# A change to a kernel

A Trainium2 kernel in raw Bass. Each change is traced through the code before it is run; then its result is given, and at the end why.

## The inputs

From the reference program:

~~~python
kernel_name = 'mk_lm_tower_d1_tok_ids768_r4_43e9fb'
~~~

The reference program's inputs, by name, type and shape:

~~~text
x: int32 [64, 128]
L0_tok_weight: float32 [50257, 192]
L0_attn_gate1: float32 []
L0_attn_in_proj_w: float32 [1030, 192]
L0_attn_conv_w: float32 [640, 4]
L0_attn_conv_b: float32 [640]
L0_attn_dt_bias: float32 [6]
L0_attn_A_log: float32 [6]
L0_attn_D: float32 [6]
L0_attn_norm_w: float32 [384]
L0_attn_out_proj_w: float32 [192, 384]
L0_ffn_Wsc: float32 [192, 4]
L0_ffn_bsc: float32 [4]
L0_ffn_W1c: float32 [4, 192, 768]
L0_ffn_b1c: float32 [4, 768]
L0_ffn_W2c: float32 [4, 768, 192]
L0_ffn_b2c: float32 [4, 192]
L0_ffn_Wsu: float32 [192, 4]
L0_ffn_bsu: float32 [4]
L0_ffn_W1u: float32 [4, 192, 768]
L0_ffn_b1u: float32 [4, 768]
L0_ffn_W2u: float32 [4, 768, 192]
L0_ffn_b2u: float32 [4, 192]
~~~

## The kernel

This version passes the check below. Parts that the changes do not touch are left out, as marked.

~~~python
from contextlib import ExitStack
import concourse.bass as bass
from concourse import mybir
F32 = mybir.dt.float32
I32 = mybir.dt.int32
BF16 = mybir.dt.bfloat16
ALU = mybir.AluOpType
ACT = mybir.ActivationFunctionType
AX = mybir.AxisListType
ds = bass.ds
P = 128
SEQS, L = 64, 128
NT = SEQS * L
D = 192
DB = D - P
GS = 4
NG = SEQS // GS
GL = GS * L
INNER, STATE, TAPS, HD = 384, 128, 4, 64
HEADS = INNER // HD
XBC = INNER + 2 * STATE
XT, ZT = XBC // P, INNER // P
# ... lines 23 to 26 left out
NE = 4
# ... lines 28 to 32 left out
UT = 2
TL = UT * P
TT = tuple((n // TL + NE + 1) // 2 for n in (NT, NT - CAP))
# ... lines 36 to 41 stand in the diff
EARLY = 8
FIRST = 2
LISTING = FIRST + SEARCH + 2
LIST_V = (4, 4)
LIST_T = SEQS // sum(LIST_V)
CREDIT = 1
# ... lines 48 to 50 left out
KNOWN_ROWS = GL * (2 * KNOWN - 1)
SW = 32
MAGIC = 12582912.0
# ... lines 54 to 63 stand in the diff
def wait_apart(eng, sem, value, marks):
    if not (isinstance(value, int) and value <= 0):
        eng.wait_ge(sem, value)
        if not isinstance(value, int):
            eng.sem_inc(marks, 1)
class Chain:
    def __init__(self, eng, sem, turn, steps):
        self.eng, self.sem, self.base, self.steps, self.n = eng, sem, turn * steps, steps, 0
    def __call__(self, ins, marks=None):
        self.n += 1
        ins.then_inc(self.sem, 1)
        if marks is None:
            self.eng.wait_ge(self.sem, self.base + self.n)
        else:
            wait_apart(self.eng, self.sem, self.base + self.n, marks)
    def end(self):
        assert self.n == self.steps, (self.n, self.steps)
# ... lines 81 to 88 left out
    return 0 if g < 0 else g // 2 + 1 + (g == NG - 1)
def listed(p, n):
# ... lines 91 to 97 stand in the diff
    for t in range(turns):
        body(t, *groups(t))
def build(nc, A, out):
    with ExitStack() as ctx:
        def sb(name, shape, dt=F32, c=ctx):
            return c.enter_context(nc.sbuf_tensor(name, shape, dt))
        def sem(name):
            return ctx.enter_context(nc.semaphore(name))
        def bank(name):
            return ctx.enter_context(nc.psum_tensor(name, [P, 512], F32))
        hr_dram = nc.dram_tensor("hr_dram", [NT + P, 2 * D], F32, kind="Internal").ap()
        list_c = nc.dram_tensor("list_c", [NLIST, LINE], I32, kind="Internal").ap()
        list_u = nc.dram_tensor("list_u", [NLIST, LINE], I32, kind="Internal").ap()
        out_rows = out.rearrange("b l c -> (b l) c")
        ident = sb("ident", [P, P])
        ones = sb("ones", [P, P])
# ... lines 114 to 120 stand in the diff
        xids = sb("xids", [P, SEQS], I32)
        w4 = sb("w4", [P, NE])
# ... lines 123 to 136 left out
        iota = sb("iota", [1, 2 * TT[0] + 2])
        base_e = sb("base_e", [1, NE])
# ... lines 139 to 143 left out
        xn = sb("xn", [P, GS, D], c=a)
        xt_a, xt_b = sb("xt_a", [P, 2, GL], c=a), sb("xt_b", [P, 2, GL], c=a)
# ... lines 146 to 149 left out
        mix = sb("mix", [P, 2, HEADS, P], c=a)
        cbm = sb("cbm", [P, P], c=a)
        xd = sb("xd", [P, 2, INNER], c=a)
        wo = sb("wo", [P, ZT, D], c=a)
# ... lines 154 to 160 stand in the diff
        hx = sb("hx", [P, 4, GS, D], c=a)
        q1 = sb("q1", [P, 3, GS], c=a)
        st1, mv1 = sb("st1", [P, GS, 6], c=a), sb("mv1", [P, GS, 2], c=a)
        rstd1, more1, shift1, minus1, var1 = (sb(n, [P, 2, GS], c=a) for n in ("rstd1", "more1", "shift1", "minus1", "var1"))
        dab, dtu = (sb(n, [P, 2, GS, HEADS], c=a) for n in ("dab", "dtu"))
        sd = sb("sd", [P, 2, GS, SIDE], c=a)
# ... lines 167 to 169 left out
        seg_c = sb("seg_c", [P, 2, 7], c=a)
        ybuf = sb("ybuf", [P, 2, ZT, GL], c=a)
        ysq = sb("ysq", [P, ZT, GL], c=a)
        rs = sb("rs", [P, GS], c=a)
# ... lines 174 to 180 stand in the diff
        dst = sb("dst", [P, 2 * GS, NE], c=a)
        dest = sb("dest", [P, 2 * GS], c=a)
# ... lines 183 to 203 left out
        tp, mm0, mm1, sg0, sg1, cx, yb, misc = (bank(n) for n in ("tp", "mm0", "mm1", "sg0", "sg1", "cx", "yb", "misc"))
# ... lines 205 to 208 left out
        PFC, OUTC = 0, 128
        s_ids, s_wa, s_wc, s_wu, s_fill = sem("token_ids"), sem("weights_a"), sem("weights_c"), sem("weights_u"), sem("lists_filled")
        s_clear = sem("fill_values")
        s_const, s_prep, s_pe_, s_sig = sem("constants"), sem("prepared"), sem("exp_a_log"), sem("exp_gate")
        s_idx, s_q, s_rd = sem("gather_index"), sem("quant_scale"), sem("rounded")
        s_gath = [sem(f"gathered{p}") for p in range(2)]
        s_vr = sem("var1_s")
        s_ve, s_rstd, s_rs1, s_xn, s_hx = sem("stats1"), sem("rstd1_s"), sem("norm1_s"), sem("xn_s"), sem("hx_s")
        s_tr1, s_xt = sem("transposed1"), sem("xt_s")
        s_mm, s_ci, s_cv, s_xbc, s_z = sem("projected"), sem("conv_started"), sem("conv_done"), sem("xbc_s"), sem("z_s")
        s_zc = sem("z_copied")
        s_nr2 = sem("norm2_s")
        s_dab, s_u, s_dt = sem("dt_abs"), sem("dt_exp"), sem("dt_s")
        s_side, s_sdc, s_sdt = sem("side_products"), sem("side_copied"), sem("side_transposed")
        s_ct, s_rows, s_sg, s_e, s_cx, s_xd, s_m, s_yp, s_yd, s_y2 = (sem(n) for n in (
# ... lines 224 to 231 stand in the diff
        ch = {n: sem(f"chain_{n}") for n in STEPS}
        s_cmp, s_cnt, s_tab, s_slot = sem("compared"), sem("counted"), sem("tiles_listed"), sem("slots_found")
        s_su = [sem(f"listed_u{p}") for p in range(2)]
        s_dts, s_free = sem("dt_values"), sem("stage_a_done")
        s_early = sem("early_units_listed")
        marks_dve, marks_pe, marks_pool, marks_act, marks_sp = (
            sem(f"marks_{n}") for n in ("dve", "pe", "pool", "act", "sp"))
# ... lines 239 to 245 stand in the diff
            "unit_rest", "tile_out"))
        f_id, f_is, f_g, f_og, f_s = ([sem(f"{n}{v}") for v in range(2)] for n in (
# ... lines 248 to 265 left out
        def load_biases(eng, to, names, done):
            for dst_, name in zip(to, names):
                eng.dma_start(dst_[:, :], A[name]).then_inc(done, 16)
# ... lines 269 to 277 left out
        def experts_sp(sp, store):
# ... lines 279 to 287 left out
            def load_ids(to, m, i, v, done):
                row = sp.value_load(turn_of[m][0:1, 0, ds(2 * i + v, 1)], min_val=0, max_val=NLIST - TL)
                rows = (list_c, list_u)[m][ds(row, TL), :].rearrange("(p t) o -> p t o", t=UT)
                sp.dma_start(to[:, v, :, :], rows).then_inc(done, 16)
            before = [0]
            def body(m, i, v, turn_):
                wait_apart(sp, f_g[v], 16 * UT * turn_, marks_sp)
                load_ids(ids, m, i, v, f_id[v])
                if not (isinstance(turn_, int) and turn_ < 1):
                    wait_apart(sp, f_s[v], 16 * UT * (turn_ - 1), marks_sp)
                    bm, bi, bv = unit_back(m, i, v, before[0], 2)
                    load_ids(ids_s, bm, bi, bv, f_is[v])
# ... lines 300 to 320 left out
        def _(sp):
            sp.dma_start(xids[:, :], A["x_t"]).then_inc(s_ids, 16)
            for dst_, src in (
                (win_a[:, :], A["w_in"][0:P, :]), (win_b[0:DB, :], A["w_in"][P:D, :]), (win_b[DB:P, :], A["w_in"][P:D, :]),
                (cw[:, :, :], A["conv_w"].rearrange("(m p) k -> p m k", p=P)),
                (cb[:, :], A["conv_b"]),
                (nega[:, :], A["a_log"]), (dskip[:, :], A["d_skip"]),
                (nw[:, :], A["norm_w"]), (gate[:, :], A["gate"]),
# ... lines 329 to 335 stand in the diff
                sp.dma_start(dst_, src).then_inc(s_wa, 16)
            sp.wait_ge(s_clear, 1)
            sp.dma_start(hr_dram[NT:NT + P, :], zrow[:, :]).then_inc(s_fill, 16)
            sp.wait_ge(s_xn, 1)
# ... lines 340 to 342 left out
            def emptied(list_, half):
                rows = slice(half * (P // 2), (half + 1) * (P // 2))
# ... lines 345 to 350 left out
            def body(t, g1, g2, g3, g4, g5):
                if g5 is not None:
                    sp.wait_ge(s_xn2, g5 + 1)
                    if g2 is not None:
                        sp.wait_ge(s_ci, XT * g2 + 5)
                    sp.dma_start(hr_by_seq[:, GS * g5:GS * (g5 + 1), :], hr[:, g5 % 2, :, :]).then_inc(s_st[g5 % 2], 16)
# ... lines 357 to 359 left out
        def _(pool):
            chain = [0]
            def link(ins):
                chain[0] += 1
# ... lines 364 to 369 stand in the diff
                nc.gpsimd.affine_select(out=t_[:, :], in_=ones[:, :], compare_op=ALU.is_ge, fill=0.0, base=off,
                                        pattern=[[pat, P]], channel_multiplier=mul)
            link(nc.gpsimd.affine_select(out=ident[:, :], in_=ones[:, :], compare_op=ALU.is_equal, fill=0.0, base=0,
# ... lines 373 to 379 stand in the diff
            pool.wait_ge(s_ids, 16)
            def gather(g):
# ... lines 382 to 385 left out
                for j in range(GS):
                    nc.gpsimd.indirect_dma_start(
                        out=gath[:, p, j, :], out_offset=None, in_=A["table"][:, :],
                        in_offset=bass.IndirectOffsetOnAxis(ap=gidx[:, p, j:j + 1], axis=0)).then_inc(s_gath[p], 16)
            def norm1(g):
                p, norm_link = g % 2, Chain(pool, ch["norm"], g, STEPS["norm"])
# ... lines 392 to 395 left out
                nc.gpsimd.tensor_scalar(var1[:, p, :], var1[:, p, :], LNEPS, None, ALU.add).then_inc(s_vr, 1)
                pool.wait_ge(s_vr, g + 1)
                norm_link(nc.gpsimd.tensor_tensor(more1[:, p, :], var1[:, p, :], neghalf[:, :], ALU.pow))
                nc.gpsimd.tensor_tensor(rstd1[:, p, :], more1[:, p, :], q1[:, 1, :], ALU.mult).then_inc(s_rstd, 1)
# ... lines 400 to 405 stand in the diff
                        return
                    p, js = g3 % 2, slice(j * L, (j + 1) * L)
                    if j == 0:
                        pool.wait_ge(s_z, g3 + 1)
# ... lines 410 to 420 stand in the diff
                    pool.wait_ge(s_ve2, g4 + 1)
# ... lines 422 to 427 stand in the diff
                        return
                    b, first = of
# ... lines 430 to 432 left out
                    pool.wait_ge(s_dest, CREDIT + b + 1)
                    for j in range(n) if part is None else range(part * n // 2, (part + 1) * n // 2):
                        nc.gpsimd.indirect_dma_start(
# ... lines 436 to 442 stand in the diff
                    pool.wait_ge(s_mm, (XT + ZT) * NG)
                    for v in range(2):
                        gather_unit(0, 0, v, 0)
# ... lines 446 to 451 stand in the diff
                    list_tokens()
                    return
                gate_y(0)
                list_tokens(0)
                rms()
# ... lines 457 to 462 stand in the diff
                gate_y(3)
                if t + 1 < NG:
                    norm1(t + 1)
            def list_dropped(i, p, n):
                c0 = i * sum(LIST_V) + p * LIST_V[0]
# ... lines 468 to 473 left out
            def gather_unit(m, i, v, turn_):
# ... lines 475 to 479 left out
                rows = hr_dram[0:KNOWN_ROWS, :] if isinstance(unit, int) and unit < EARLY else hr_dram[:, :]
                for t in range(UT):
                    nc.gpsimd.indirect_dma_start(
                        out=xg[:, v, t, :], out_offset=None, in_=rows,
                        in_offset=bass.IndirectOffsetOnAxis(ap=ids[:, v, t, 0:1], axis=0)).then_inc(f_g[v], 16)
# ... lines 485 to 512 left out
            nc.gpsimd.iota(tok[:, :, :], pattern=[[L, SEQS], [0, LINE]], base=0, channel_multiplier=1)
            nc.gpsimd.memset(zrow[:, :], 0.0)
            norm1(0)
# ... lines 516 to 529 stand in the diff
            turn(0, 3, 3, unit_body)
            for p in range(2):
                wait_apart(pool, s_st[p], CREDIT + 16 * (NG // 2), marks_pool)
# ... lines 533 to 563 left out
        def _(act):
# ... lines 565 to 573 left out
            def body(t, g1, g2, g3, g4, g5):
# ... lines 575 to 617 left out
                def normed():
# ... lines 619 to 625 left out
                    last.then_inc(s_xn, 1)
                def with_rest():
                    if g1 is None:
                        return
                    wait(act, s_h1, 2 * (g1 - 3))
# ... lines 631 to 634 left out
                def normed2():
# ... lines 636 to 638 left out
                    act.wait_ge(s_nr2, g5 + 1)
# ... lines 640 to 642 left out
                    last.then_inc(s_xn2, 1)
                def squares():
                    if g4 is None:
                        return
# ... lines 647 to 666 stand in the diff
                        return
                    act.wait_ge(s_side, n + 1)
                    wait(act, s_sdt, n)
                    nc.scalar.activation(side_s[:, :], tp[:, 0:P], ACT.Identity, bias=side_c[:, 0:1],
                                         scale=side_c[:, 1:2]).then_inc(s_sdc, 1)
# ... lines 672 to 676 left out
                def exp_logits():
                    if batch(g5) is None:
                        return
                    b, first = batch(g5)
                    n = GS * (g5 + 1 - first)
                    act.wait_ge(s_d, CREDIT + b + 1)
# ... lines 683 to 697 stand in the diff
                    return
                decays(0)
                start(0)
                start(1)
# ... lines 702 to 711 stand in the diff
                start(4)
                exp_steps()
# ... lines 714 to 725 stand in the diff
            def copy_x(unit):
                act.wait_ge(f_t, unit + 1)
                nc.scalar.copy(fx_a[:, :], tp[:, 0:TL])
# ... lines 729 to 732 left out
            act.wait_ge(s_wa, n_wa)
# ... lines 734 to 747 left out
            def unit_body(m, i, v, turn_):
                unit = 2 * turn_ + v
                if not (isinstance(unit, int) and unit < 1):
                    gelus(*unit_back(m, i, v, before[0], 1), unit - 1)
# ... lines 752 to 775 stand in the diff
            act.wait_ge(s_tab, 1)
            act.wait_ge(s_free, 1)
            for p in range(2):
                act.wait_ge(s_st[p], CREDIT + 16 * (NG // 2))
# ... lines 780 to 791 left out
        def _(pe):
# ... lines 793 to 799 stand in the diff
                    nc.tensor.transpose(tp[:, t * P:(t + 1) * P], xg[:, v, t, D:D + P], ident[:, :])
                    last = nc.tensor.transpose(tp[0:DB, TL + t * P:TL + (t + 1) * P], xg[:, v, t, D + P:2 * D], ident[:, :])
                last.then_inc(f_t, 1)
            def body(t, g1, g2, g3, g4, g5):
                def cap(v):
                    return min(v, NG)
# ... lines 806 to 815 left out
                def step_sums():
# ... lines 817 to 820 left out
                    mmul(sg1[:, HPB * P:(HPB + 1) * P], drep[:, :], le[:, :], start=True, stop=True).then_inc(s_ct, 1)
# ... lines 822 to 831 left out
                def y(j):
# ... lines 833 to 836 left out
                    for h in range(HEADS):
                        r = (h % 2) * HD
                        last = mmul(yb[r:r + HD, (h // 2) * P:(h // 2 + 1) * P], xd[:, j % 2, h * HD:(h + 1) * HD],
                                    mix[:, j % 2, h, :], start=True, stop=True)
                    last.then_inc(s_yp, 1)
                def side():
# ... lines 843 to 856 stand in the diff
                                        start=(n == 0), stop=(n == len(parts) - 1))
                    last.then_inc(s_side, 1)
                def side_back():
                    n = side_turns(t)
                    if n is None:
                        return
                    pe.wait_ge(s_sdc, n + 1)
                    wait(pe, s_sd, n)
                    wait(pe, s_h1, 2 * cap(t - 3))
                    if t >= 5:
                        pe.wait_ge(s_dest, CREDIT + batches(t - 5))
                    nc.tensor.transpose(misc[:, 0:P], side_s[:, :], ident[:, :]).then_inc(s_sdt, 1)
                def project(m):
# ... lines 870 to 872 left out
                    if m < 2:
                        pe.wait_ge(s_xt, 2 * g2 + 1 + m)
                    if m < 2:
                        wait(pe, s_zc, ZT * (g2 - 1) + m + 2)
                    elif g2 == 0:
                        wait(pe, s_cv, m - 5)
                    elif m - 2 < XT:
                        pe.wait_ge(s_cv, XT * g2 + m - 1)
                    else:
                        pe.wait_ge(s_zc, ZT * g2 + m - 1 - XT)
                    column = lambda m_: INNER + m_ * P if m_ < XT else (m_ - XT) * P
                    mmul(tile_bank(g2, m)[:, :], win_a[:, column(m):column(m) + P], xt_a[:, p, :], start=True, stop=False)
                    if m % 2 == 1:
                        for n in range(2):
                            r, c0 = slice(n * DB, (n + 1) * DB), column(m - 1 + n)
                            mmul(tile_bank(g2, m - 1 + n)[:, :], win_b[r, c0:c0 + P], xt_b[r, p, :], start=False, stop=True).then_inc(s_mm, 1)
                def out_product(q):
                    if g4 is None:
                        return
                    wait(pe, s_h1, 2 * g4 + q)
                    if q == 0:
                        pe.wait_ge(s_sd, side_turns(t) + 1)
                    for j in range(2):
                        for c in range(ZT):
                            last = mmul(misc[:, OUTC + j * D:OUTC + (j + 1) * D],
# ... lines 898 to 925 stand in the diff
                        return
                    b, first = of
                    n = GS * (g + 1 - first)
                    pe.wait_ge(s_oh, CREDIT + b + 1)
                    wait(pe, s_dest, CREDIT + b)
                    wait(pe, s_h1, 2 * cap(t - 3 if t <= LAST_SSD else t - 2))
# ... lines 932 to 937 left out
                    for j in range(n - 1):
                        mmul(misc[:, PFC + (j + 1) * NE:PFC + n * NE], ones[:, :],
                             oh[:, j, 0, :].unsqueeze(1).broadcast_to([P, n - 1 - j, NE]), start=False, stop=False)
# ... lines 941 to 947 stand in the diff
                    seg(1)
                    prefixes()
                    cbx(1)
# ... lines 951 to 960 stand in the diff
                    transpose_x(0, 0)
                    out_product(0)
# ... lines 963 to 971 left out
                prefixes()
# ... lines 973 to 981 stand in the diff
                project(4)
                cbx(2)
# ... lines 984 to 996 stand in the diff
            pipeline(body)
# ... lines 998 to 1025 left out
            def count(n):
                pe.wait_ge(s_cmp, n + 1)
                mmul(misc[:, 0:NC], ones_b[:, :], cnt_a[:, :], start=True, stop=False)
                mmul(misc[:, 0:NC], lt_b[:, :], cnt_b[:, :], start=False, stop=True).then_inc(s_cnt, 1)
# ... lines 1030 to 1050 left out
            pe.wait_ge(s_wc, n_w)
            pe.wait_ge(s_early, 1)
# ... lines 1053 to 1061 stand in the diff
            side_back()
            out_product(0)
# ... lines 1064 to 1066 left out
            pe.wait_ge(s_yd, GS * NG)
            unit_out(0, 0, 0, 0, nothing)
# ... lines 1069 to 1081 stand in the diff
            turn(0, FIRST + 1, FIRST + 1, searching)
            pe.wait_ge(s_tab, 1)
# ... lines 1084 to 1091 left out
            end = 2 * (before[0] + n)
# ... lines 1093 to 1096 left out
        def _(dve):
            v = nc.vector
            ts, tt, stt = v.tensor_scalar, v.tensor_tensor, v.scalar_tensor_tensor
# ... lines 1100 to 1125 left out
            def clip(g):
# ... lines 1127 to 1138 left out
            for c in range(ZT):
                ts(wo[:, c, :], wo[:, c, :], nw[:, c:c + 1], gate[:, 0:1], ALU.mult, ALU.mult)
# ... lines 1141 to 1146 stand in the diff
                b5, first5 = batch(g5) or (None, None)
                n5 = 0 if b5 is None else GS * (g5 + 1 - first5)
                slot = (t + 1) % 2
# ... lines 1150 to 1153 left out
                def side_read():
                    n = side_turns(t)
                    if n is None:
                        return
# ... lines 1158 to 1163 stand in the diff
                    if g2 is None:
                        return
                    stt(out=dab[:, g2 % 2, :, :], in0=sd[:, slot, :, DTR:DTR + HEADS], scalar=-1.0,
                        in1=sd[:, slot, :, DTR:DTR + HEADS],
                        op0=ALU.mult, op1=ALU.max).then_inc(s_dab, 1)
                def softplus():
# ... lines 1170 to 1187 left out
                    for jj in range(2):
                        for rep in range(2):
                            to = drep[:, :].rearrange("p (q b r) -> p q b r", q=2, b=2)
# ... lines 1191 to 1196 left out
                def conv(m):
# ... lines 1198 to 1201 left out
                    src = tile_bank(g2, m)[:, :].rearrange("p (j t) -> p j t", j=GS)
# ... lines 1203 to 1235 left out
                def residual(q):
# ... lines 1237 to 1239 left out
                    if q == 0:
                        dve.wait_ge(s_rs, g4 + 1)
                        dve.wait_ge(s_hx, g4 + 1)
                        wait(dve, s_st[p], CREDIT + 16 * (g4 // 2))
                    dve.wait_ge(s_o, 2 * g4 + q + 1)
# ... lines 1245 to 1249 left out
                def stats2():
                    if g4 is None:
                        return
                    dve.wait_ge(s_h1, 2 * g4 + 2)
                    wait(dve, s_xn2, g4)
                    norm_stats(lambda j: hr[:, g4 % 2, j, 0:D], st2, mv2, minus2[:, :], var2[:, :],
                               chains["h1"]).then_inc(s_ve2, 1)
                    chains["h1"].end()
                def logits():
                    if b5 is None:
# ... lines 1260 to 1268 stand in the diff
                    link.end()
                def pick():
# ... lines 1271 to 1273 left out
                    at = slice(GS * first5, GS * (g5 + 1))
                    dve.wait_ge(s_el, CREDIT + b5 + 1)
                    wait(dve, s_dest, CREDIT + b5)
# ... lines 1277 to 1282 left out
                    v.tensor_reduce(more[:, :], oh[:, 0:n5, 0, :].rearrange("p j e -> p e j"), AX.X, ALU.add).then_inc(s_oh, 1)
# ... lines 1284 to 1288 left out
                def places():
# ... lines 1290 to 1350 left out
                stats2()
                y(3)
                if t + 1 < NG:
# ... lines 1354 to 1359 stand in the diff
            nf = [0]
            def step_on(ins):
# ... lines 1362 to 1364 left out
            def turn_table(m, counts):
# ... lines 1366 to 1379 left out
                at = slice(EARLY if m == 0 else 0, 2 * TT[m] + 2)
# ... lines 1381 to 1533 left out
            side_read, logits, residual, stats2, pick, places = body(NG + 2, *groups(NG + 2))
# ... lines 1535 to 1540 left out
            pick()
            unit_weights(0, 1, 0, 2)
            finish_tiles(0, 0)
# ... lines 1544 to 1551 stand in the diff
            rest(0, 1, 1, 1)
            unit_weights(0, FIRST, 0, 4)
            places()
            dve.wait_ge(s_dest, CREDIT + BATCHES)
            dve.sem_inc(s_free, 1)
# ... lines 1557 to 1585 left out
            finish_tiles(0, before[0] + n - 1)
# ... lines 1587 to 1593 stand in the diff
    import numpy as np
    import concourse.bacc as bacc
    from concourse.bass_utils import run_bass_kernel_spmd as run
    def rows(v):
        return np.broadcast_to(np.asarray(v).reshape(1, -1), (P, np.asarray(v).size))
    def zeros(shape):
        return np.zeros(shape, np.float32)
    def columns(*parts):
        return np.concatenate([block for _, block in parts], axis=1)
# ... lines 1603 to 1608 left out
        return (np.concatenate([scale, bias], axis=1) * used[:, None]).astype(np.float32)
    def by_part(b):
        return np.asarray(b).reshape(NE * FC, P).T
    a = {
        "x_t": np.asarray(x).T, "table": L0_tok_weight, "w_in": np.asarray(L0_attn_in_proj_w).T, "conv_w": L0_attn_conv_w,
# ... lines 1614 to 1625 stand in the diff
        "seg_c": sum_rows(),
        "w4": np.broadcast_to(np.arange(NE, 0, -1, dtype=np.float32), (P, NE)),
        "iota": np.arange(2 * TT[0] + 2, dtype=np.float32).reshape(1, 2 * TT[0] + 2),
# ... lines 1629 to 1642 left out
~~~

## The check

Each version is built for the chip and then run in the instruction-level simulator with its race detector on. The run must end, and the outputs must be finite and agree with the reference within bounds. A version can fail by a data race, a semaphore race, a deadlock, NaN or inf, wrong values, a read of memory that it has not written, or a refusal by the build. The simulator fills memory that was never written with NaN and refuses most reads of bytes that still belong to an earlier tile.

## Change 1, to the kernel above

~~~diff
--- before.py
+++ after.py
@@ -36,6 +36,8 @@
 LEAST = (NT // (2 * TL), 1)
 BITS = 28
 R8, MSR, DTR = 0, 2 * NE, 2 * NE + 1
+XR = DTR + HEADS
+RING = 8
 RANKS = 4
 PER = 3
 SEARCH = BITS // (2 * PER)
@@ -54,10 +56,10 @@
 QMAX, QEPS, LNEPS = 127.0, 1e-8, 1e-5
 NO_SLOT = 40000.0
 HPB = HEADS // 2
-SIDE = DTR + HEADS
+SIDE = XR + 2 * NE
 SERIES = (2.0, 0.666663159, 0.400248537, 0.279614188, 0.281746573)
 ROWS = 32
-STEPS = dict(norm=3, quant=2, clip=3, tap=10, soft=9, ssd=4, h1=2, pick1=1, pick2=6, place=2, find=6)
+STEPS = dict(norm=5, quant=2, clip=3, tap=10, soft=9, ssd=4, h1=2, pick1=1, pick2=6, place=2, find=6, route=4)
 def wait(eng, sem, value):
     if not (isinstance(value, int) and value <= 0):
         eng.wait_ge(sem, value)
@@ -91,7 +93,7 @@
     groups = [1] + [2] * (NG // 2 - 1) + [1]
     return 16 * GS * sum(groups[p:n:2])
 def side_turns(t):
-    return t - 1 if t >= 1 else None
+    return t - 1 if 1 <= t <= NG + 2 else None
 def groups(t):
     return (t - k if 0 <= t - k < NG else None for k in range(5))
 def pipeline(body, turns=LAST_SSD + 1):
@@ -114,7 +116,7 @@
         le = sb("le", [P, P])
         lt = sb("lt", [P, P])
         gt = sb("gt", [P, P])
-        neghalf, magic = sb("neghalf", [P, GS]), sb("magic", [P, 1])
+        neghalf, half, magic = sb("neghalf", [P, GS]), sb("half", [P, GS]), sb("magic", [P, 1])
         fill = sb("fill", [P, NLIST // P * LINE // 2], I32)
         zrow = sb("zrow", [P, 2 * D])
         tok = sb("tok", [P, SEQS, LINE], I32)
@@ -154,7 +156,10 @@
         nw, dskip = sb("nw", [P, ZT], c=a), sb("dskip", [P, ZT], c=a)
         nega = sb("nega", [P, HEADS], c=a)
         gate = sb("gate", [P, 1], c=a)
-        wr_a, wr_b = sb("wr_a", [P, SW], c=a), sb("wr_b", [DB, SW], c=a)
+        wr_a, wr_b = sb("wr_a", [P, 2 * NE], c=a), sb("wr_b", [DB, 2 * NE], c=a)
+        b_route, wy = sb("b_route", [P, 2 * NE], c=a), sb("wy", [P, ZT, SW], c=a)
+        lgt, yw = sb("lgt", [P, RING, GS, 2 * NE], c=a), sb("yw", [P, GS, 2 * NE], c=a)
+        al = sb("al", [P, 2, GS], c=a)
         wd_a, wd_b, wq = sb("wd_a", [P, SW], c=a), sb("wd_b", [DB, SW], c=a), sb("wq", [P, SW], c=a)
         side_c, side_s = sb("side_c", [P, 2], c=a), sb("side_s", [P, P], c=a)
         gidx = sb("gidx", [P, 2, GS], I32, c=a)
@@ -174,7 +179,6 @@
         hr = sb("hr", [P, 2, GS, 2 * D], c=a)
         st2, mv2 = sb("st2", [P, GS, 6], c=a), sb("mv2", [P, GS, 2], c=a)
         rstd2, shift2, minus2, var2 = (sb(n, [P, GS], c=a) for n in ("rstd2", "shift2", "minus2", "var2"))
-        x2t_a, x2t_b = sb("x2t_a", [P, GL], c=a), sb("x2t_b", [DB, GL], c=a)
         dl, el, pk = (sb(n, [P, 2 * GS, 2, NE], c=a) for n in ("dl", "el", "pk"))
         oh = sb("oh", [P, 2 * GS, 2, NE], c=a)
         m8, e8, s8 = (sb(n, [P, 2 * GS, 2], c=a) for n in ("m8", "e8", "s8"))
@@ -224,8 +228,8 @@
             "step_sums", "step_sum_rows", "seg_sums", "decays", "cb_and_x", "xd_s", "mixed", "y_product", "y_read", "y_gated"))
         s_sq, s_sd, s_rs, s_o, s_h1, s_ve2, s_rstd2, s_xn2 = (sem(n) for n in (
             "y_squared", "side_values", "rms", "out_product", "h1_s", "stats2", "rstd2_s", "xn2_s"))
-        s_tr2, s_x2t, s_d, s_el, s_oh, s_pf, s_dest = (sem(n) for n in (
-            "transposed2", "x2t_s", "logits", "router_exp", "one_hot", "prefixes", "dest_s"))
+        s_d, s_el, s_oh, s_pf, s_dest = (sem(n) for n in (
+            "logits", "router_exp", "one_hot", "prefixes", "dest_s"))
         s_st = [sem(f"stored{p}") for p in range(2)]
         s_sc = [sem(f"listed{p}") for p in range(2)]
         c_pool = sem("pool_chain")
@@ -239,7 +243,10 @@
         c_setup, c_find = sem("chain_setup"), sem("chain_lists")
         block = ctx.enter_context(nc.Block())
         hr_by_seq = hr_dram[0:NT, :].rearrange("(b l) c -> l b c", l=L)
-        n_wa = 16 * 20
+        s_mean, s_wot, s_wots, s_fused, s_wy = (sem(n) for n in (
+            "route_means", "w_out_transposed", "w_out_turned", "route_fused", "route_weights"))
+        s_xw, s_lg = sem("route_from_x"), sem("route_values")
+        n_wa = 16 * 21
         n_w = 16 * (2 + 4 * NE)
         f_w, f_t, f_x, f_m1, f_ge, f_m2, f_r, f_o = (sem(n) for n in (
             "unit_weights", "unit_transposed", "unit_x", "unit_hidden_product", "unit_gelu", "tile_out_product",
@@ -329,7 +336,7 @@
                 (wo[:, :, :], A["w_out"].rearrange("(m p) n -> p m n", p=P)),
                 (wr_a[:, :], A["w_route"][0:P, :]), (wr_b[:, :], A["w_route"][P:D, :]),
                 (wd_a[:, :], A["w_dt"][0:P, :]), (wd_b[:, :], A["w_dt"][P:D, :]),
-                (wq[:, :], A["w_sq"]), (side_c[:, :], A["side_c"]),
+                (wq[:, :], A["w_sq"]), (side_c[:, :], A["side_c"]), (b_route[:, :], A["b_route"]),
                 (seg_c[:, :, :], A["seg_c"].rearrange("p (k n) -> p k n", k=2)),
                 (w4[:, :], A["w4"]), (iota[:, :], A["iota"]), (base_e[:, :], A["base_e"]),
             ):
@@ -364,6 +371,7 @@
                 ins.then_inc(c_pool, 1)
                 pool.wait_ge(c_pool, chain[0])
             nc.gpsimd.memset(neghalf[:, :], -0.5)
+            nc.gpsimd.memset(half[:, :], 0.5)
             nc.gpsimd.memset(magic[:, :], MAGIC)
             link(nc.gpsimd.memset(ones[:, :], 1.0))
             for t_, off, mul, pat in ((le, 0, -1, 1), (lt, -1, -1, 1), (gt, -1, 1, -1)):
@@ -373,7 +381,7 @@
                                          pattern=[[-1, P]], channel_multiplier=1))
             for e in range(NE):
                 last = nc.gpsimd.memset(acc[:, e:e + 1], float(e * LIST // P))
-            for s_ in (s_oh, s_el, s_dest, s_x2t, s_d, *s_st):
+            for s_ in (s_oh, s_el, s_dest, s_d, *s_st):
                 pool.sem_inc(s_, CREDIT)
             last.then_inc(s_const, 1)
             pool.wait_ge(s_const, 1)
@@ -400,6 +408,9 @@
                 pool.wait_ge(s_rstd, g + 1)
                 nc.gpsimd.tensor_tensor(more1[:, p, :], rstd1[:, p, :], q1[:, 1, :], ALU.add)
                 nc.gpsimd.tensor_tensor(shift1[:, p, :], minus1[:, p, :], rstd1[:, p, :], ALU.mult).then_inc(s_rs1, 1)
+                norm_link(nc.gpsimd.tensor_tensor(al[:, p, :], var1[:, p, :], half[:, :], ALU.pow))
+                norm_link(nc.gpsimd.tensor_scalar(al[:, p, :], al[:, p, :], 1.0, None, ALU.add))
+                norm_link.end()
             def body(t, g1, g2, g3, g4, g5):
                 def gate_y(j):
                     if g3 is None:
@@ -410,11 +421,38 @@
                         pool.wait_ge(s_zc, ZT * (g3 + 1))
                     pool.wait_ge(s_yd, GS * g3 + j + 1)
                     nc.gpsimd.tensor_tensor(ybuf[:, p, :, js], ybuf[:, p, :, js], zs[:, p, :, js], ALU.mult).then_inc(s_y2, 1)
+                slot = (t + 1) % 2
+                route_link = None if g4 is None else Chain(pool, ch["route"], g4, STEPS["route"])
+                def by_row(t_):
+                    return t_.unsqueeze(2).broadcast_to([P, GS, 2 * NE])
+                def route_x():
+                    if g2 is None:
+                        return
+                    pool.wait_ge(s_sd, side_turns(t) + 1)
+                    nc.gpsimd.tensor_tensor(lgt[:, (g2 + 1) % RING, :, :], sd[:, slot, :, XR:XR + 2 * NE],
+                                            by_row(al[:, g2 % 2, :]), ALU.mult).then_inc(s_xw, 1)
                 def rms():
                     if g4 is None:
                         return
                     pool.wait_ge(s_sd, side_turns(t) + 1)
-                    nc.gpsimd.tensor_tensor(rs[:, :], sd[:, (t + 1) % 2, :, MSR], neghalf[:, :], ALU.pow).then_inc(s_rs, 1)
+                    nc.gpsimd.tensor_tensor(rs[:, :], sd[:, slot, :, MSR], neghalf[:, :], ALU.pow).then_inc(s_rs, 1)
+                def route_y():
+                    if g4 is None:
+                        return
+                    to = lgt[:, (g4 + 1) % RING, :, :]
+                    pool.wait_ge(s_rs, g4 + 1)
+                    route_link(nc.gpsimd.tensor_tensor(yw[:, :, :], sd[:, slot, :, R8:R8 + 2 * NE], by_row(rs[:, :]), ALU.mult))
+                    pool.wait_ge(s_xw, g4 + 1)
+                    route_link(nc.gpsimd.tensor_tensor(yw[:, :, :], yw[:, :, :], to, ALU.add))
+                def route():
+                    if g4 is None:
+                        return
+                    to = lgt[:, (g4 + 1) % RING, :, :]
+                    route_link(nc.gpsimd.tensor_tensor(yw[:, :, :], yw[:, :, :], by_row(rstd2[:, :]), ALU.mult))
+                    route_link(nc.gpsimd.tensor_tensor(to, yw[:, :, :], b_route[:, :].unsqueeze(1).broadcast_to([P, GS, 2 * NE]),
+                                                       ALU.add))
+                    route_link.end()
+                    pool.sem_inc(s_lg, 1)
                 def norm2():
                     if g4 is None:
                         return
@@ -422,6 +460,7 @@
                     nc.gpsimd.tensor_tensor(rstd2[:, :], var2[:, :], neghalf[:, :], ALU.pow).then_inc(s_rstd2, 1)
                     pool.wait_ge(s_rstd2, g4 + 1)
                     nc.gpsimd.tensor_tensor(shift2[:, :], minus2[:, :], rstd2[:, :], ALU.mult).then_inc(s_nr2, 1)
+                    route()
                 def list_tokens(part=None):
                     of, g = listed_turn(t)
                     if of is None:
@@ -436,7 +475,7 @@
                             out=list_c[:, :], out_offset=bass.IndirectOffsetOnAxis(ap=desti[:, p, j:j + 1], axis=0),
                             in_=tok[:, GS * first + j, :], in_offset=None).then_inc(s_sc[p], 16)
                 if t > LAST_SSD:
-                    return rms, norm2, list_tokens
+                    return rms, route_y, norm2, list_tokens
                 if t == LAST_SSD:
                     for p in range(2):
                         pool.wait_ge(s_st[p], CREDIT + 16 * (KNOWN - p))
@@ -446,6 +485,7 @@
                     gate_y(0)
                     gate_y(1)
                     rms()
+                    route_y()
                     gate_y(2)
                     gate_y(3)
                     norm2()
@@ -457,6 +497,8 @@
                 gate_y(1)
                 if t + 2 < NG:
                     gather(t + 2)
+                route_x()
+                route_y()
                 gate_y(2)
                 norm2()
                 list_tokens(1)
@@ -516,14 +558,15 @@
             nc.gpsimd.memset(fill[:, :], DUMMY).then_inc(s_clear, 1)
             pool.wait_ge(s_clear, 1)
             pipeline(body)
-            rms, norm2, list_tokens = body(NG + 2, *groups(NG + 2))
+            rms, route_y, norm2, list_tokens = body(NG + 2, *groups(NG + 2))
             rms()
+            route_y()
             unit_body(0, 1, 0, 1)
             norm2()
             gather_unit(0, 1, 1, 1)
             list_tokens()
             scatter_unit(0, 0)
-            rms, norm2, list_tokens = body(NG + 3, *groups(NG + 3))
+            _, _, _, list_tokens = body(NG + 3, *groups(NG + 3))
             unit_body(0, 2, 0, 2)
             list_tokens()
             unit_body(0, 2, 1, 2)
@@ -647,20 +690,15 @@
                     act.wait_ge(s_y2, GS * (g4 + 1))
                     wait(act, s_side, side_turns(t))
                     nc.scalar.activation(ysq[:, :, :], ybuf[:, g4 % 2, :, :], ACT.Square).then_inc(s_sq, 1)
-                def from_tp(g, k, half):
+                def from_tp(half):
                     rows = (P, DB)[half]
-                    if g is None:
-                        return
-                    if k == 2:
-                        act.wait_ge(s_tr2, 2 * g + half + 1)
-                        wait(act, s_side, side_turns(t))
-                        nc.scalar.copy((x2t_a, x2t_b)[half][:, :], tp[0:rows, :]).then_inc(s_x2t, 1)
-                    else:
-                        act.wait_ge(s_tr1, 2 * g + half + 1)
-                        wait(act, s_mm, (XT + ZT) * (g - 1))
-                        for r in ((0,), (0, DB))[half]:
-                            last = nc.scalar.copy((xt_a, xt_b)[half][r:r + rows, g % 2, :], tp[0:rows, :])
-                        last.then_inc(s_xt, 1)
+                    if g1 is None:
+                        return
+                    act.wait_ge(s_tr1, 2 * g1 + half + 1)
+                    wait(act, s_mm, (XT + ZT) * (g1 - 1))
+                    for r in ((0,), (0, DB))[half]:
+                        last = nc.scalar.copy((xt_a, xt_b)[half][r:r + rows, g1 % 2, :], tp[0:rows, :])
+                    last.then_inc(s_xt, 1)
                 def copy_side():
                     n = side_turns(t)
                     if n is None:
@@ -683,15 +721,13 @@
                     wait(act, s_oh, CREDIT + b)
                     nc.scalar.activation(el[:, 0:n, :, :], dl[:, 0:n, :, :], ACT.Exp).then_inc(s_el, 1)
                 if t > LAST_SSD:
-                    return normed2, squares, from_tp, copy_side, exp_logits
+                    return normed2, squares, copy_side, exp_logits
                 if t == LAST_SSD:
                     decays(0)
                     decays(1)
                     normed2()
                     squares()
-                    from_tp(g5, 2, 0)
                     decays(2)
-                    from_tp(g5, 2, 1)
                     decays(3)
                     copy_side()
                     copy_x(0)
@@ -702,10 +738,8 @@
                 decays(1)
                 normed2()
                 squares()
-                from_tp(g5, 2, 0)
                 start(2)
                 start(3)
-                from_tp(g5, 2, 1)
                 decays(2)
                 normed()
                 copy_side()
@@ -714,12 +748,12 @@
                 start(5)
                 exp_logits()
                 with_rest()
-                from_tp(g1, 1, 0)
+                from_tp(0)
                 decays(3)
                 silus()
                 if t + 1 < NG:
                     rounded(t + 1)
-                from_tp(g1, 1, 1)
+                from_tp(1)
                 start(6)
                 start(7)
                 sum_rows()
@@ -752,24 +786,19 @@
                 copy_x(unit)
             act.wait_ge(s_early, 1)
             act.wait_ge(s_wc, n_w)
-            normed2, squares, from_tp, copy_side, exp_logits = body(NG + 2, *groups(NG + 2))
+            normed2, squares, copy_side, exp_logits = body(NG + 2, *groups(NG + 2))
             normed2()
             squares()
-            from_tp(NG - 2, 2, 0)
-            from_tp(NG - 2, 2, 1)
             copy_side()
             copy_x(1)
             exp_logits()
             gelus(0, 0, 0, 0)
             gelus(0, 0, 1, 1)
-            normed2, squares, from_tp, copy_side, exp_logits = body(NG + 3, *groups(NG + 3))
+            normed2, _, _, exp_logits = body(NG + 3, *groups(NG + 3))
             normed2()
             copy_x(2)
-            from_tp(NG - 1, 2, 0)
-            from_tp(NG - 1, 2, 1)
-            copy_side()
+            exp_logits()
             copy_x(3)
-            exp_logits()
             gelus(0, 1, 0, 2)
             turn(0, 2, 2, unit_body)
             turn(0, 3, 3, unit_body)
@@ -793,7 +822,19 @@
             mmul = nc.tensor.matmul
             pe.wait_ge(s_const, 1)
             pe.wait_ge(s_wa, n_wa)
+            mmul(misc[:, 0:2 * NE], ones[:, :], wr_a[:, :], start=True, stop=False)
+            mmul(misc[:, 0:2 * NE], ones[0:DB, :], wr_b[:, :], start=False, stop=True).then_inc(s_mean, 1)
             pe.wait_ge(s_prep, 1)
+            for c in range(ZT):
+                nc.tensor.transpose(yb[:, c * P:(c + 1) * P], wo[:, c, 0:P], ident[:, :])
+                last = nc.tensor.transpose(cx[0:DB, c * P:(c + 1) * P], wo[:, c, P:D], ident[:, :])
+            last.then_inc(s_wot, 1)
+            pe.wait_ge(s_wots, 1)
+            for c in range(ZT):
+                to = misc[:, OUTC + 2 * NE * c:OUTC + 2 * NE * (c + 1)]
+                mmul(to, ysq[:, 0, c * P:(c + 1) * P], wd_a[:, XR:XR + 2 * NE], start=True, stop=False)
+                last = mmul(to, ysq[0:DB, 1, c * P:(c + 1) * P], wd_b[:, XR:XR + 2 * NE], start=False, stop=True)
+            last.then_inc(s_fused, 1)
             def transpose_x(v, turn_):
                 pe.wait_ge(f_g[v], 16 * UT * (turn_ + 1))
                 for t in range(UT):
@@ -843,14 +884,14 @@
                     if side_turns(t) is None:
                         return
                     parts = []
+                    wait(pe, s_sdc, side_turns(t))
                     if g2 is not None:
                         parts += [(wd_a[:, :], xt_a[:, g2 % 2, :]), (wd_b[:, :], xt_b[0:DB, g2 % 2, :])]
                     if g4 is not None:
+                        pe.wait_ge(s_wy, 1)
                         pe.wait_ge(s_sq, g4 + 1)
                         parts += [(wq[:, :], ysq[:, c, :]) for c in range(ZT)]
-                    if g5 is not None:
-                        pe.wait_ge(s_x2t, CREDIT + 2 * g5 + 2)
-                        parts += [(wr_a[:, :], x2t_a[:, :]), (wr_b[:, :], x2t_b[:, :])]
+                        parts += [(wy[:, c, :], ybuf[:, g4 % 2, c, :]) for c in range(ZT)]
                     for n, (weights_, rows) in enumerate(parts):
                         for j in range(GS):
                             last = mmul(tp[j * SW:(j + 1) * SW, 0:P], weights_, rows[:, j * L:(j + 1) * L],
@@ -898,28 +939,21 @@
                                         ybuf[:, g4 % 2, c, (2 * q + j) * L:(2 * q + j + 1) * L],
                                         wo[:, c, :], start=(c == 0), stop=(c == ZT - 1))
                     last.then_inc(s_o, 1)
-                def to_tp(g, k, half):
-                    if g is None:
+                def to_tp(half):
+                    if g1 is None:
                         return
                     rows, c0 = (P, DB)[half], half * P
                     n = side_turns(t)
                     if half == 0:
-                        pe.wait_ge((s_xn, s_xn2)[k - 1], g + 1)
-                        if k == 2:
-                            wait(pe, s_x2t, CREDIT + 2 * g)
-                            wait(pe, s_xt, 2 * cap(t))
-                            wait(pe, s_sdc, n)
-                        else:
-                            wait(pe, s_xt, 2 * g)
-                            wait(pe, s_x2t, CREDIT + 2 * (t - 3))
-                            if n is not None:
-                                pe.wait_ge(s_sdc, n + 1)
+                        pe.wait_ge(s_xn, g1 + 1)
+                        wait(pe, s_xt, 2 * g1)
+                        if n is not None:
+                            pe.wait_ge(s_sdc, n + 1)
                     else:
-                        pe.wait_ge((s_xt, s_x2t)[k - 1], (0, CREDIT)[k - 1] + 2 * g + 1)
+                        pe.wait_ge(s_xt, 2 * g1 + 1)
                     for j in range(GS):
-                        src = xn[:, j, c0:c0 + rows] if k == 1 else hr[:, g % 2, j, D + c0:D + c0 + rows]
-                        last = nc.tensor.transpose(tp[0:rows, j * L:(j + 1) * L], src, ident[:, :])
-                    last.then_inc((s_tr1, s_tr2)[k - 1], 1)
+                        last = nc.tensor.transpose(tp[0:rows, j * L:(j + 1) * L], xn[:, j, c0:c0 + rows], ident[:, :])
+                    last.then_inc(s_tr1, 1)
                 def prefixes():
                     of, g = listed_turn(t)
                     if of is None:
@@ -941,7 +975,7 @@
                     mmul(misc[:, PFC:PFC + n * NE], ones[:, :], acc[:, :].unsqueeze(1).broadcast_to([P, n, NE]),
                          start=False, stop=True).then_inc(s_pf, 1)
                 if t > LAST_SSD:
-                    return to_tp, side, side_back, out_product, prefixes
+                    return side, side_back, out_product, prefixes
                 if t == LAST_SSD:
                     cbx(0)
                     seg(0)
@@ -951,10 +985,8 @@
                     y(0)
                     seg(2)
                     cbx(2)
-                    to_tp(g5, 2, 0)
                     y(1)
                     seg(3)
-                    to_tp(g5, 2, 1)
                     side()
                     cbx(3)
                     side_back()
@@ -973,9 +1005,7 @@
                 y(0)
                 cbx(1)
                 project(2)
-                to_tp(g5, 2, 0)
                 project(3)
-                to_tp(g5, 2, 1)
                 seg(2)
                 y(1)
                 side()
@@ -984,13 +1014,13 @@
                 side_back()
                 project(5)
                 out_product(0)
-                to_tp(g1, 1, 0)
+                to_tp(0)
                 seg(3)
                 y(2)
                 project(6)
                 cbx(3)
                 out_product(1)
-                to_tp(g1, 1, 1)
+                to_tp(1)
                 step_sums()
                 project(7)
                 y(3)
@@ -1053,9 +1083,7 @@
             pe.wait_ge(s_zc, ZT * NG)
             pe.wait_ge(s_e, GS * NG)
             hidden_product(0, 0, 0, nothing)
-            to_tp, side, side_back, out_product, prefixes = body(NG + 2, *groups(NG + 2))
-            to_tp(NG - 2, 2, 0)
-            to_tp(NG - 2, 2, 1)
+            side, side_back, out_product, prefixes = body(NG + 2, *groups(NG + 2))
             side()
             pe.wait_ge(s_sdc, NG + 2)
             transpose_x(1, 0)
@@ -1069,13 +1097,8 @@
             prefixes()
             transpose_x(0, 1)
             hidden_product(0, 0, 2, nothing)
-            to_tp, side, side_back, out_product, prefixes = body(NG + 3, *groups(NG + 3))
-            to_tp(NG - 1, 2, 0)
-            to_tp(NG - 1, 2, 1)
-            side()
-            pe.wait_ge(s_sdc, NG + 3)
+            _, _, _, prefixes = body(NG + 3, *groups(NG + 3))
             transpose_x(1, 1)
-            side_back()
             unit_out(0, 0, 1, 1, nothing)
             prefixes()
             turn(0, FIRST, FIRST, searching)
@@ -1141,6 +1164,13 @@
             ts(nega[:, :], nega[:, :], -1.0, None, ALU.mult).then_inc(s_prep, 1)
             dve.wait_ge(s_prep, 1)
             link(v.memset(drep[:, :], 0.0))
+            dve.wait_ge(s_mean, 1)
+            stt(out=wd_a[:, XR:XR + 2 * NE], in0=misc[:, 0:2 * NE], scalar=-1.0 / D, in1=wr_a[:, :], op0=ALU.mult, op1=ALU.add)
+            stt(out=wd_b[:, XR:XR + 2 * NE], in0=misc[0:DB, 0:2 * NE], scalar=-1.0 / D, in1=wr_b[:, :], op0=ALU.mult, op1=ALU.add)
+            dve.wait_ge(s_wot, 1)
+            v.tensor_copy(ysq[:, 0, 0:ZT * P], yb[:, 0:ZT * P])
+            v.tensor_copy(ysq[0:DB, 1, 0:ZT * P], cx[0:DB, 0:ZT * P]).then_inc(s_wots, 1)
+            v.memset(wy[:, :, :], 0.0)
             def body(t, g1, g2, g3, g4, g5):
                 chains = {n: Chain(dve, ch[n], g, STEPS[n]) for n, g in (
                     ("soft", g2), ("tap", g2), ("ssd", g3), ("h1", g4)) if g is not None}
@@ -1158,6 +1188,7 @@
                     dve.wait_ge(s_sdt, n + 1)
                     if g4 is not None:
                         wait(dve, s_rs, g4)
+                    wait(dve, s_xw, min(t - 2, NG))
                     v.tensor_copy(sd[:, slot, :, :], misc[:, 0:P].rearrange("p (j r) -> p j r", j=GS)[:, :, 0:SIDE]).then_inc(s_sd, 1)
                     dve.wait_ge(s_sd, n + 1)
                 def steps_abs():
@@ -1260,9 +1291,9 @@
                         return
                     link = chains["pick1"]
                     wait(dve, s_el, CREDIT + b5)
-                    two = sd[:, :, :, :].rearrange("p s j r -> p (s j) r")
-                    rows = two if n5 > GS else sd[:, slot, :, :]
-                    lg = rows[:, :, R8:R8 + 2 * NE].rearrange("p j (r e) -> p j r e", r=2)
+                    at = (first5 + 1) % RING
+                    lg = lgt[:, at:at + n5 // GS, :, :].rearrange("p s j (r e) -> p (s j) r e", r=2)
+                    dve.wait_ge(s_lg, g5 + 1)
                     link(v.tensor_reduce(m8[:, 0:n5, :], lg, AX.X, ALU.max))
                     tt(dl[:, 0:n5, :, :], lg, m8[:, 0:n5, :].unsqueeze(3).broadcast_to([P, n5, 2, NE]),
                        ALU.subtract).then_inc(s_d, 1)
@@ -1354,6 +1385,10 @@
                     clip(t + 1)
                 if t + 1 == LAST_SSD:
                     early_units()
+                if t == 0:
+                    dve.wait_ge(s_fused, 1)
+                    v.tensor_copy(wy[:, :, R8:R8 + 2 * NE],
+                                  misc[:, OUTC:OUTC + ZT * 2 * NE].rearrange("p (c e) -> p c e", c=ZT)).then_inc(s_wy, 1)
                 for n in ("tap", "ssd"):
                     if n in chains:
                         chains[n].end()
@@ -1544,8 +1579,7 @@
             places()
             rest(0, 1, 0, 1)
             unit_weights(0, 1, 1, 3)
-            side_read, logits, residual, stats2, pick, places = body(NG + 3, *groups(NG + 3))
-            side_read()
+            _, logits, _, _, pick, places = body(NG + 3, *groups(NG + 3))
             logits()
             pick()
             finish_tiles(1, 0)
@@ -1587,7 +1621,7 @@
             rest(1, n - 1, 1, before[0] + n - 1)
             finish_tiles(1, before[0] + n - 1)
 _INS = ["x_t", "table", "w_in", "conv_w", "conv_b", "a_log", "d_skip", "norm_w", "gate", "w_out",
-        "w_route", "w_dt", "w_sq", "side_c", "seg_c", "w4", "iota", "base_e", "w1c", "w2c", "b1c", "b2c", "w1u", "w2u", "b1u", "b2u"]
+        "w_route", "w_dt", "w_sq", "side_c", "b_route", "seg_c", "w4", "iota", "base_e", "w1c", "w2c", "b1c", "b2c", "w1u", "w2u", "b1u", "b2u"]
 def kernel(x, L0_tok_weight, L0_attn_gate1, L0_attn_in_proj_w, L0_attn_conv_w, L0_attn_conv_b, L0_attn_dt_bias,
            L0_attn_A_log, L0_attn_D, L0_attn_norm_w, L0_attn_out_proj_w, L0_ffn_Wsc, L0_ffn_bsc, L0_ffn_W1c, L0_ffn_b1c,
            L0_ffn_W2c, L0_ffn_b2c, L0_ffn_Wsu, L0_ffn_bsu, L0_ffn_W1u, L0_ffn_b1u, L0_ffn_W2u, L0_ffn_b2u):
@@ -1614,12 +1648,13 @@
         "conv_b": np.asarray(L0_attn_conv_b).reshape(XT, P).T, "a_log": rows(L0_attn_A_log),
         "d_skip": np.repeat(np.asarray(L0_attn_D), HD).reshape(ZT, P).T, "norm_w": np.asarray(L0_attn_norm_w).reshape(ZT, P).T,
         "gate": rows(L0_attn_gate1), "w_out": np.asarray(L0_attn_out_proj_w).T,
-        "w_route": columns((R8, np.concatenate([L0_ffn_Wsc, L0_ffn_Wsu], axis=1)), (MSR, zeros((D, SW - MSR)))),
+        "w_route": np.concatenate([L0_ffn_Wsc, L0_ffn_Wsu], axis=1),
+        "b_route": rows(np.concatenate([L0_ffn_bsc, L0_ffn_bsu])),
         "w_dt": columns((R8, zeros((D, DTR))), (DTR, np.asarray(L0_attn_in_proj_w).T[:, PROJ - HEADS:]),
                         (DTR + HEADS, zeros((D, SW - DTR - HEADS)))),
         "w_sq": columns((R8, zeros((P, MSR))), (MSR, np.ones((P, 1), np.float32)), (DTR, zeros((P, SW - DTR)))),
         "side_c": np.stack([
-            np.tile(np.concatenate([L0_ffn_bsc, L0_ffn_bsu, np.full(1, LNEPS, np.float32), L0_attn_dt_bias,
+            np.tile(np.concatenate([zeros(MSR), np.full(1, LNEPS, np.float32), L0_attn_dt_bias,
                                     zeros(SW - DTR - HEADS)]), GS),
             np.tile(np.concatenate([np.ones(MSR, np.float32), np.full(1, 1.0 / INNER, np.float32),
                                     np.ones(SW - DTR, np.float32)]), GS)], axis=1),
~~~

### Trace

1. The hunks in order.
- Constants: `XR`=15, `RING`=8, `SIDE`=23, `norm`=5, `route`=4. `side_turns` ends at t=18.
- Buffers: `half`, `wr_a`, `wr_b` (now 8 wide), `b_route`, `wy`, `lgt`, `yw`, `al`. `x2t_a` and `x2t_b` go.
- Semaphores: `s_tr2` and `s_x2t` go. `s_mean`, `s_wot`, `s_wots`, `s_fused`, `s_wy`, `s_xw`, `s_lg` come. `n_wa` becomes 16*21, with one more DMA.
- Pool: `al`, `route_x`, `route_y`, `route`.
- ACT: the second `from_tp` is removed and the tail is reordered.
- PE: a weight-fusing preamble in `misc`, `yb`, `cx`. `side` gains the `wy` parts, and `to_tp` serves only group g1.
- DVE: centred weights, copies to `ysq`, `wy`, an `s_xw` wait, and `logits` from `lgt`.
- Host: `b_route`, and `side_c` with zeros in the first 8 rows.

2. Is the algebra the same? `more1 = rstd1 + q1` and `shift1 = minus1*rstd1` give x + LN(x), so its centred part is xn*(sqrt(var)+1). `al` is `var1` to the power 0.5, plus 1, and `var1` already holds `LNEPS`. Logits become rstd2*(rs*(y@wo@Wc) + al*(xn@Wc)) + b, where Wc is W less its column means, as the `stt` with `-1.0 / D` makes it. `ones` times `wr_a` plus `ones[0:DB]` times `wr_b` sums all 192 rows. The expression matches, provided the hidden lines scale `var1` by the squared quantisation scale, which `more1*q1` implies.

3. Shapes. Side rows: 8 + 1 + 6 + 17 = 32, in both `side_c` columns. XR..22 fits in SW=32 and does not touch MSR=8 or DTR=9..14. `w_dt` is zero in columns 0..7, so R8 holds only the y part. The `wy` memset precedes the copy into its R8 columns on DVE. Transposes give `yb` [128,384] and `cx` [64,384], and `ysq[:, 0, 0:384]` and `ysq[0:DB, 1, 0:384]` fit GL=512. All operands are fp32; each `stt` has one PSUM input and each Pool operand is in SBUF.

4. Preamble order. PE signals `s_mean` before it waits for `s_prep`; DVE signals `s_prep` before it waits for `s_mean`, so there is no cycle. `s_prep` rides on a DVE instruction after the scaling of `wo`, and that queue is strict FIFO. `s_wots` follows both `stt` instructions, so `wd_a` and `wd_b` are ready for the fused products. Could three `start=True` groups in `misc` damage one another? Each start clears bits over the bank, as the Trainium skill's PSUM page says, but group c has had its second matmul before c+1 starts. Their data stays.

5. Chain counts. `norm` had 3 links and gains 2: 5. `route` has two in `route_y` and two in `route`: 4, and both are called for g4=0..15 (turns 3..18). At t=19 g4 is None. Side turns are 1..18, hence 18 increments of `s_sdc`, matching `pe.wait_ge(s_sdc, NG + 2)`.

6. `al` and `var1`. The new `pow` reads `var1` after the instruction that signals `s_rs1`. Could Pool's `norm1` rewrite `var1[p]` for g+2? Its stats need `gather(g+2)`, issued in Pool turn g, after `norm1(g)` and its last chain wait. Ordered. `route_x` in turn t reads `al[(t-1)%2]` before `norm1(t+1)` rewrites it behind its chain waits.

7. `sd` slots. `side_read` at t reuses the slot of t-2. `wait(dve, s_xw, min(t-2, NG))` covers `route_x` of turn t-2. `wait(dve, s_rs, g4)` covers `rms` of turn t-1, which follows `route_y` of t-2 and its chain waits. At t=18 the `s_xw` value is 16, exactly the total.

8. `lgt`. Slot (g+1)%8. Batches start at 0, 1, 3, 5, 7, 9...; first=5 takes slots 6,7 and first=7 takes 0,1, so no pair wraps. `dve.wait_ge(s_lg, g5 + 1)` follows Pool's chain-waited final add. Reuse comes 8 groups later, behind an `s_sd` wait that follows the old `logits` on DVE.

9. `tp` after the removals. `side` now has `wait(pe, s_sdc, side_turns(t))`. The xt copies of turn t-1 are covered by `project(1)`, which waits `s_xt >= 2*g2+2`. `to_tp(0)` keeps `s_sdc >= n+1`, and half 1 waits `s_xt >= 2*g1+1`. In the tail, `side` at t=18 follows `hidden_product(0,0,0)`, whose waits are left out; the removed `to_tp` there named no unit copy either.

10. Deadlock. `route_x` at t=1 waits `s_sd >= 1`; that needs ACT `normed(1)`, fed by `norm1(1)` from Pool turn 0. At t>=3 `rms` makes the same wait earlier. `logits` at t needs `route` of Pool turn t-1, fed by `stats2` of DVE turn t-1. In the tail ACT runs `exp_logits` before `copy_x(3)`; DVE reaches `logits(19)` after `rest(0,1,0,1)`, whose waits are hidden, but the PE work before it on the page, up to `hidden_product(0,0,2)`, needs only `copy_x(2)`. No cycle shows.

11. The `wy` copy. At the end of DVE turn 0 it reads `misc[:, 128:152]`. PE's `side_back` of turn 1 writes `misc[:, 0:128]`, same bank. Is it ordered? PE waits `s_wy` only from turn 3. At turn 1, `wait(pe, s_sd, 0)` and `s_h1` at -4 emit nothing. `s_sdc >= 1` follows ACT `normed(1)`, then `norm1(1)`, then group 1's statistics on DVE, apparently just before this copy. The conv-start waits of ACT are left out and may or may not add an edge. Bytes are disjoint. In time, the copy is next on DVE, while PE must sit through the Pool norm chain, ACT's normalisation and the side copy. A collision in time looks remote, yet the order is not proved by printed lines. The first overwrite of the same bytes, `out_product` at turn 3, is closed by `pe.wait_ge(s_wy, 1)`.

12. Weighing. Values, counts, ring and slot reuse close. The riskiest new access is the `wy` copy against `side_back` of turn 1. Its bytes are closed by the `s_wy` wait, and its bank only by a long chain starting one DVE instruction earlier. If the detector judges that bank pair by missing edges, a data race would come first. The forecast leans to a pass, with that reservation.

Verdict before the run: it passes the check (chance of passing: 62 in 100).

### Result

The version failed with a data race.

~~~text
PsumBankConflict: PSUM bank conflict (core 0): PE WRITE(misc) and the earlier DVE READ(misc) both use PSUM bank 7, partitions 0-31, and nothing orders them: the earlier instruction is DVE instruction #39 and engine PE is only synchronized with DVE instructions through #38.
Prior Instruction I-10356 : DVE TensorCopy wait:S[route_fused]>=1 out=[dt.float32@wy_set:[[96, 128], [32, 3], [1, 8]]] in=[dt.float32@misc_set+128:[[512, 128], [1, 24]]]  update:S[route_weights]++1
Current Instruction I-5680 :  PE Matmult wait:S[side_copied]>=1 out=[dt.float32@misc_set:[[512, 128], [1, 128]]] in=[dt.float32@ident_set:[[128, 128], [1, 128]], dt.float32@side_s_set:[[128, 128], [1, 128]]] start_tensor_calc=True stop_tensor_calc=True is_transpose=True tile_size=(128, 128) tile_position=(0, 0)  update:S[side_transposed]++1
~~~

## Trying a fix

Step 11 found this pair. DVE #39, the `wy` copy updating `route_weights`, reads `misc_set+128`; PE's `side_back` transpose of turn 1 writes `misc` from column 0, in the same PSUM bank 7. PE is synchronized only through DVE #38, and `pe.wait_ge(s_wy, 1)` first stands in turn 3.

~~~diff
--- before.py
+++ after.py
@@ -903,4 +903,6 @@
                         return
                     pe.wait_ge(s_sdc, n + 1)
+                    if t == 1:
+                        pe.wait_ge(s_wy, 1)
                     wait(pe, s_sd, n)
                     wait(pe, s_h1, 2 * cap(t - 3))
~~~

PE now waits for the completed `wy` copy before its first write of `misc` in the pipeline, and later writes follow in PE's queue. The copy waits only for `s_fused`, signalled in PE's preamble, and DVE already passed #38 on the way to this transpose, so no cycle arises. No count changes. The remaining risk is a second fault that this one hid, most likely in the reordered tail, where several waits are not printed. Chance of passing: 73 in 100.

The patched version passed the check.

The passing run confirms that PE's wait on `s_wy` before the turn 1 transpose orders the bank pair, that the tail finishes and that no second fault was hidden; the patched version was not run on a chip. The patch cures the fault with one real edge. It gives up no part of the change. The later wait in `side` is now redundant but harmless. The preamble's other PSUM reads are already closed by `s_wots`.

## Why change 1 failed

The deciding rule, on the Trainium skill's PSUM page, is that two engines must be ordered per bank and 32-partition quadrant, not per byte. Before the change, `wait(pe, s_sd, n)` kept `side_back` behind the previous `side_read`, and its waits on `s_h1` and, from turn 5, `s_dest` stood for the other DVE work tied to `misc`. At n = 0 the pipeline had made no such read, so the empty waits were enough.

On a chip an overlap would raise `PSUM_COLLISION` and damage data. DVE issues the copy right after #38, while PE likely waits through Pool and ACT work, so an actual overlap is unlikely but not excluded (not run).

The trace in hindsight. Step 11 found the exact pair, the bank and the two empty waits, and wrote that "the order is not proved by printed lines". It then called a collision in time "remote", and step 12 leaned to a pass. Elapsed time was assumed to count, although the stated check is a race detector, which counts edges.

The printed code decided it, except for the waits that are left out, ACT's conv-start waits among them; the message shows that they add no edge past #38. The copy is the last DVE work printed for turn 0, after `clip(t + 1)`, and its only increment is `s_wy`. A chain from `clip(1)` through `norm1(1)` and ACT can cover DVE work only before the copy. Step 12's "chain starting one DVE instruction earlier" is precisely a missing edge.

Step 4 takes the scaled `wo` as finished because a later instruction in the same DVE queue signals `s_prep`. The patched version keeps that order unchanged and passed the check. The recounts of the chain lengths, the `s_xw` maximum of 16 and the ring slots hold.

To carry over. When a change adds a one-off read of a PSUM bank that another engine writes in the same quadrants, even in disjoint columns, find that engine's first later write there. Require before it a wait that is met only once the read is done, for example through the read's own semaphore or one raised by a later compute instruction on the reading engine. A chain that starts at an earlier instruction on the reading engine is no order, however long it takes.
